# When the GPSIMD queue may begin the first scatter of normalised rows into expert order

A Trainium2 kernel in raw Bass, reviewed for correctness before it was run.

## The reference

~~~python
import numpy as np
import jax
import jax.numpy as jnp
def _softmax(x, axis=-1):
    return jax.nn.softmax(x, axis=axis)
def _gelu(x):
    return jax.nn.gelu(x, approximate=True)
def _silu(x):
    return jax.nn.silu(x)
def _sigmoid(x):
    return jax.nn.sigmoid(x)
def _layernorm(x, axis=-1, eps=1e-05):
    m = jnp.mean(x, axis=axis, keepdims=True)
    v = jnp.var(x, axis=axis, keepdims=True)
    return (x - m) / jnp.sqrt(v + eps)
def _scatter_add(tgt, idx, src, axis=0):
    return tgt.at[idx].add(src)
def _segment_sum(src, seg, n):
    return jax.ops.segment_sum(src, seg, n)
kernel_name = 'mk_flamingo_gated_d1_seqx_r4_4b00b1'
def setup_inputs(seed: int=0):
    np.random.seed(seed)
    _w = jnp.asarray
    def _rec_inputs():
        import jax
        import jax.numpy as jnp
        _rk = jax.random.key(seed)
        x = -0.0002928 + 1 * jax.random.normal(jax.random.fold_in(_rk, 1), (8, 256, 512), jnp.float32)
        _lenS = 256 - jax.random.randint(jax.random.fold_in(_rk, 7), (8,), 0, max(1, 256 // 4) + 1, jnp.int32)
        _lenS2 = 256 - jax.random.randint(jax.random.fold_in(_rk, 8), (8,), 0, max(1, 256 // 4) + 1, jnp.int32)
        fside_S2_0 = -0.00337071 + 1.01897 * jax.random.normal(jax.random.fold_in(_rk, 11), (256,), jnp.float32)
        _ctx_2048P = jax.random.normal(jax.random.fold_in(_rk, 12), (8, 16, 512), jnp.float32)
        _ctx_2048c = jax.random.dirichlet(jax.random.fold_in(_rk, 512), 0.3 * jnp.ones((16,), jnp.float32), (8, 256))
        _ctx_2048t = jnp.einsum('bsk,bkd->bsd', _ctx_2048c, _ctx_2048P)
        _ctx_2048t = _ctx_2048t * jax.lax.rsqrt(jnp.mean(jnp.square(_ctx_2048t)) + 1e-12) * 0.953939
        ctx_2048 = 0.000675642 + 1.00031 * (_ctx_2048t + 0.3 * jax.random.normal(jax.random.fold_in(_rk, 612), (8, 256, 512), jnp.float32))
        _g = jax.random.normal(jax.random.fold_in(_rk, 9001), (2, 1), jnp.float32)
        _g = jnp.sign(_g) * jnp.maximum(jnp.abs(_g), 1.0) + (_g == 0) * 1.0
        g_xattn = _g[0]
        g_ffn = _g[1]
        return (x, fside_S2_0, ctx_2048, g_xattn, g_ffn)
    x, fside_S2_0, ctx_2048, g_xattn, g_ffn = _rec_inputs()
    def _L0_xattn_setup():
        import jax, jax.numpy as jnp
        import numpy as np
        key = jax.random.key(seed)
        ks = jax.random.split(key, 5)
        B, D, L, NH = (2, 256, 512, 8)
        H = D // NH
        return {'v': jax.random.normal(ks[0], (B, D, L), jnp.float32), 'k': jax.random.normal(ks[1], (H, L), jnp.float32) * 0.1, 'bias': jax.random.normal(ks[2], (D,), jnp.float32), 'x1': jax.random.normal(ks[3], (B, D, L), jnp.float32), 'x2': jax.random.normal(ks[4], (B, D, L), jnp.float32), 'num_heads': NH}
    _L0_xattn_all = _L0_xattn_setup()
    _L0_xattn_in = {k: v for k, v in _L0_xattn_all.items() if k in ('k',)}
    del _L0_xattn_all
    def _L0_ffn_setup():
        import jax, jax.numpy as jnp
        import numpy as np
        SEQ, BS, H, I, E = (512, 4, 512, 1024, 8)
        key = jax.random.key(seed)
        ks = jax.random.split(key, 5)
        s = 0.02
        return {'hidden_states': jax.random.normal(ks[0], (SEQ, BS, H), dtype=jnp.float32), 'router_w': jax.random.normal(ks[1], (H, E), dtype=jnp.float32) * s, 'gate_w': jax.random.normal(ks[2], (E, H, I), dtype=jnp.float32) * s, 'up_w': jax.random.normal(ks[3], (E, H, I), dtype=jnp.float32) * s, 'down_w': jax.random.normal(ks[4], (E, I, H), dtype=jnp.float32) * s}
    _L0_ffn_all = _L0_ffn_setup()
    _L0_ffn_in = {k: v for k, v in _L0_ffn_all.items() if k in ('router_w', 'gate_w', 'up_w', 'down_w')}
    del _L0_ffn_all
    return {'x': x, 'fside_S2_0': fside_S2_0, 'ctx_2048': ctx_2048, 'g_xattn': g_xattn, 'g_ffn': g_ffn, 'L0_xattn_k': _L0_xattn_in['k'], 'L0_ffn_router_w': _L0_ffn_in['router_w'], 'L0_ffn_gate_w': _L0_ffn_in['gate_w'], 'L0_ffn_up_w': _L0_ffn_in['up_w'], 'L0_ffn_down_w': _L0_ffn_in['down_w']}
def reference(x, fside_S2_0, ctx_2048, g_xattn, g_ffn, L0_xattn_k, L0_ffn_router_w, L0_ffn_gate_w, L0_ffn_up_w, L0_ffn_down_w):
    import jax
    import jax.numpy as jnp
    def _L0_xattn_ref(v, k, bias, x1, x2, num_heads):
        import jax, jax.numpy as jnp
        import numpy as np
        B, D, L = v.shape
        H = D // num_heads
        fft_size = 2 * L
        vr = v.reshape(B, H, num_heads, L)
        x1r = x1.reshape(B, H, num_heads, L)
        x2r = x2.reshape(B, H, num_heads, L)
        kv = vr[:, :, :, None, :] * x2r[:, :, None, :, :]
        k_f = jnp.fft.rfft(k.astype(jnp.float32), n=fft_size)
        y = jnp.fft.irfft(jnp.fft.rfft(kv, n=fft_size) * k_f[None, :, None, None, :], n=fft_size)[..., :L]
        skip = bias.astype(jnp.float32).reshape(H, num_heads)[None, :, :, None, None]
        y = y + kv * skip
        out = jnp.einsum('bhijl,bhil->bhjl', y, x1r)
        return out.reshape(B, D, L)
    def _L0_ffn_ref(hidden_states, router_w, gate_w, up_w, down_w):
        import jax, jax.numpy as jnp
        import numpy as np
        SEQ, BS, H, I, E = (512, 4, 512, 1024, 8)
        router_logits = jnp.einsum('sbh,he->sbe', hidden_states, router_w)
        routing_indices = jnp.argmax(router_logits, axis=-1)
        routing_weights = jax.nn.sigmoid(jnp.max(router_logits, axis=-1))
        out = jnp.zeros_like(hidden_states)
        for e in range(E):
            mask = (routing_indices == e)[..., None]
            g = jnp.einsum('sbh,hi->sbi', hidden_states, gate_w[e])
            u = jnp.einsum('sbh,hi->sbi', hidden_states, up_w[e])
            y = jnp.einsum('sbi,ih->sbh', jax.nn.silu(g) * u, down_w[e])
            out = out + jnp.where(mask, y, jnp.zeros((), out.dtype))
        return out
    x = x + jnp.tanh(g_xattn[0]) * _L0_xattn_ref(_layernorm(x, axis=-1), L0_xattn_k, fside_S2_0, ctx_2048, ctx_2048, 8)
    x = x + jnp.tanh(g_ffn[0]) * _L0_ffn_ref(_layernorm(x, axis=-1), L0_ffn_router_w, L0_ffn_gate_w, L0_ffn_up_w, L0_ffn_down_w)
    return x
_drawn_inputs = setup_inputs
def setup_inputs(seed=0):
    import zlib
    import numpy as np
    out = dict(_drawn_inputs(seed))
    spreads = {}
    factors = {'L0_ffn_router_w': 4.076,
     'L0_ffn_gate_w': 3.901,
     'L0_ffn_up_w': 3.817,
     'L0_ffn_down_w': 3.818}
    for name, (base, spread) in spreads.items():
        noise = np.random.default_rng([zlib.crc32(name.encode()), seed]).standard_normal(out[name].shape)
        drawn = base * np.exp(spread * noise) if base else spread * noise
        out[name] = jnp.asarray(drawn.astype(out[name].dtype))
    for name, factor in factors.items():
        out[name] = (out[name] * factor).astype(out[name].dtype)
    return out
~~~

## The kernel before

This version passed the check below.

Parts that the change does not touch are left out, as marked.

~~~python
import concourse.bass as bass
from concourse import mybir
from contextlib import ExitStack
def flamingo_layer_kernel(
    nc: bass.Bass,
    x_rows: bass.AP,
    x_back: bass.AP,
    ctx_cols: bass.AP,
    ctx_back: bass.AP,
    skip: bass.AP,
    g_xattn: bass.AP,
    g_ffn: bass.AP,
    k: bass.AP,
    router_w: bass.AP,
    gate_w: bass.AP,
    up_w: bass.AP,
    down_w: bass.AP,
    out: bass.AP,
):
    f32 = mybir.dt.float32
    f32r = mybir.dt.float32r
    i32 = mybir.dt.int32
    bf16 = mybir.dt.bfloat16
    ALU = mybir.AluOpType
    ACT = mybir.ActivationFunctionType
    AX = mybir.AxisListType.X
    P = 128
    G, _, L = x_rows.shape
    H = k.shape[0]
    J = 8
    NB = P // (2 * J)
    LB = L // P
    COL = NB * J * J
    E, _, I = gate_w.shape
    IB = I // P
    TILES = G + E + 1
    G1 = G - 2
    SPARE = 2
    GS = G - 6
    SPACE = G1 + E + SPARE * E
    FILL = 3
    EPS = 1e-5
    ROWS = G * P
    NOBODY = 2 * ROWS
    KPAD = P + L
    ROW = L + 16
    CH = 4
    CW = LB * I // CH
    MW = CH * CW
    kparts = nc.dram_tensor("kparts", [H, 2, KPAD], f32)
    x2_dram = nc.dram_tensor("x2_dram", [G, P, L], f32)
    sorted_x = nc.dram_tensor("sorted_x", [FILL * (G - 2) * P, ROW], f32)
# ... lines 53 to 199 left out
    with ctx:
        def sem(name):
            return ctx.enter_context(nc.semaphore(name))
        psum = [ctx.enter_context(nc.psum_tensor(f"bank{n}", [P, 512], f32)) for n in range(4)]
        pairs = [ctx.enter_context(nc.psum_tensor(f"pair{n}", [P, 1024], f32)) for n in range(2)]
# ... lines 205 to 267 left out
        s_ln1 = sem("s_ln1")
        s_xnc = sem("s_xnc")
        s_zfill = sem("s_zfill")
        s_count_up = sem("s_count_up")
# ... lines 272 to 307 left out
        GATE, UP, DOWN = range(3)
        ROUTE_STEPS = (4, 20, 24, 28, 41)
# ... lines 310 to 312 left out
        def pick_experts(dve, part, a, b):
            n = 0 if part == 0 else ROUTE_STEPS[1]
            V = nc.vector
# ... lines 316 to 346 left out
        def places_first(dve):
            n = ROUTE_STEPS[0]
            V = nc.vector
# ... lines 350 to 376 left out
        def places_last(dve):
            n = ROUTE_STEPS[2]
            V = nc.vector
# ... lines 380 to 390 left out
        def tile_table(dve):
            n = ROUTE_STEPS[3]
            V = nc.vector
# ... lines 394 to 479 left out
        s_out_end = sem("s_out_end")
        FIRST = 5
        def tiles(eng, body):
            eng.wait_ge(s_tab, 1)
            prior = eng.value_load(n_used[0:1, 0:1], min_val=G - 2, max_val=TILES - 2)
            last = eng.value_load(n_used[0:1, 1:2], min_val=G - 1, max_val=TILES - 1)
            body(0)
            with eng.Fori(1, TILES - 1) as t:
                with eng.If(t < last):
                    body(t)
            return last, prior
        def half_of(t, n):
            return t[:, n * (LB // 2):(n + 1) * (LB // 2), :].rearrange("p b t -> p (b t)")
        def flat(t):
            return t[:, :, :].rearrange("p b t -> p (b t)")
        with nc.Block() as block:
            @block.sync
            def _(eng):
                def rows(dram, g):
                    return dram[blk(g), :, :].rearrange("o p n -> (o p) n")
                def load_x(g, u, n):
                    wait(eng, s_xn, g - 1)
                    eng.dma_start(x_in[:, u, :], rows(x_back, g)).then_inc(s_x[u], 16)
                def load_cK(g, u):
                    wait(eng, s_kv, 2 * (g - 1))
                    eng.dma_start(cK[:, u, :], rows(ctx_back, g)).then_inc(s_cK[u], 16)
                def load_cT(g, u):
                    wait(eng, s_p, (g - 1) * 2 * LB)
                    wait(eng, s_skp, g - 1)
                    eng.dma_start(cT[:, u, :], rows(ctx_cols, g)).then_inc(s_c[u], 16)
                def load_t(g, u):
                    wait(eng, s_y, g * 2 * LB - 2 * LB)
                    back = bass.AP(kparts, 4 * g * KPAD + 1, [[1, P], [KPAD, 4], [1, L]])
                    eng.dma_start(strip[u][:, :, :].bitcast(f32), back).then_inc(s_t[u], 16)
                def load_t_first():
                    for hh, done in enumerate((s_tfirst, s_t[0])):
                        back = bass.AP(kparts, 2 * hh * KPAD + 1, [[1, P], [KPAD, 2], [1, L]])
                        eng.dma_start(strip[0][:, 2 * hh:2 * hh + 2, :].bitcast(f32), back).then_inc(done, 16)
                def store_x2(g, u):
                    eng.wait_ge(s_x2, g + 1)
                    eng.dma_start(rows(x2_dram, g), x_res[:, u, :]).then_inc(s_x2st[u], 16)
                def fill_rows(g):
                    eng.dma_start(sorted_x[blk(g - 1, FILL * P), :].rearrange("(k p) n -> p k n", p=P),
                                  fill[:, :].unsqueeze(1).broadcast_to([P, FILL, ROW])).then_inc(s_zfill, 16)
                def stage(g, u, n):
                    if known(g, lambda g: g < G - 2):
                        load_x(g + 2, u, n)
                    if known(g, lambda g: 0 < g < G - 1):
                        load_cK(g + 1, 1 - u)
                    if known(g, lambda g: g > 0):
                        load_cT(g, u)
                    if known(g, lambda g: g < G - 1):
                        load_t(g + 1, 1 - u)
                    if known(g, lambda g: g >= 2):
                        store_x2(g - 2, u)
                        eng.wait_ge(s_x2st[u], 16 * n)
                        eng.wait_ge(s_xn2, g - 1)
                    eng.dma_start(x_res[:, u, :], rows(x_rows, g)).then_inc(s_r[u], 16)
                    if known(g, lambda g: 1 <= g < G - 1):
                        fill_rows(g)
                    if isinstance(g, int) and g == G - 1:
                        eng.wait_ge(s_khi, 2 * G)
                        eng.wait_ge(s_klo, 2 * G)
                        eng.wait_ge(s_skip, 2 * G)
                        load_matrix(eng, GATE, 0)
                        eng.wait_ge(s_y, (G - 1) * 2 * LB)
                        eng.wait_ge(s_att, G - 1)
                        eng.wait_ge(s_xn, G)
                        for c in range(CH):
                            eng.dma_start(up_raw[c][:, :], weight_chunk(UP, 0, c)).then_inc(s_wup[c], 16)
                eng.dma_start(k_raw[:, :], k).then_inc(s_kin, 16)
                load_x(0, 0, 0)
                load_cK(0, 0)
                eng.wait_ge(s_const, 1)
                eng.dma_start(kparts[:, :, 0:P], fill[0:H, 0:2 * P].rearrange("h (s n) -> h s n", s=2))\
                   .then_inc(s_kout, 16)
                load_x(1, 1, 0)
                eng.wait_ge(s_khalf, 1)
                eng.dma_start(kparts[:, 0, P:KPAD], k_hi[:, :].bitcast(f32)).then_inc(s_kout, 16)
                eng.wait_ge(s_kpart, 1)
                eng.dma_start(kparts[:, 1, P:KPAD], k_lo[:, :].bitcast(f32)).then_inc(s_kout, 16)
                eng.wait_ge(s_kout, 48)
                load_t_first()
                load_cT(0, 0)
                load_cK(1, 1)
                eng.wait_ge(s_const, 2)
                stages(eng, stage)
                for g in (G - 2, G - 1):
                    store_x2(g, g % 2)
                eng.wait_ge(s_pos, 2)
                load_matrix(eng, DOWN, 0, GATE, 0)
                load_matrix(eng, GATE, 1, DOWN, 0)
                load_matrix(eng, UP, 1, GATE, 1)
                def load_three(q, before, q_before):
                    load_matrix(eng, GATE, q + 2, before, q_before)
                    load_matrix(eng, UP, q + 2, GATE, q + 2)
                    load_matrix(eng, DOWN, q + 1, UP, q + 2)
                load_three(0, UP, 1)
                with eng.Fori(1, E - 2) as q:
                    load_three(q, DOWN, q)
                load_matrix(eng, DOWN, E - 1, DOWN, E - 2)
                for u in range(2):
                    eng.wait_ge(s_x2st[u], 16 * (G // 2))
            @block.gpsimd
            def _(eng):
                nc.gpsimd.memset(fill[:, 0:L], 0.0).then_inc(s_const, 1)
                nc.gpsimd.memset(fill[:, L:ROW], float(NOBODY)).then_inc(s_const, 1)
                nc.gpsimd.memset(ident[:, :], 0.0).then_inc(s_const, 1)
                nc.gpsimd.memset(ones[:, :], 1.0).then_inc(s_const, 1)
                nc.gpsimd.memset(ones_b[:, :], 1.0).then_inc(s_const, 1)
                eng.wait_ge(s_const, 5)
                nc.gpsimd.affine_select(out=ident[:, :], in_=ident[:, :], compare_op=ALU.not_equal, fill=1.0,
                                        base=0, pattern=[[-1, P]], channel_multiplier=1).then_inc(s_const, 1)
                nc.gpsimd.affine_select(out=flip[:, :], in_=fill[:, 0:P], compare_op=ALU.not_equal, fill=1.0,
                                        base=1 - P, pattern=[[1, P]], channel_multiplier=1).then_inc(s_const, 1)
                nc.gpsimd.affine_select(out=upper_b[:, :], in_=ones_b[:, :], compare_op=ALU.is_gt, fill=0.0,
                                        base=0, pattern=[[1, P]], channel_multiplier=-1).then_inc(s_const, 1)
                nc.gpsimd.affine_select(out=upto[:, :, :], in_=ones[:, :].rearrange("p (a b) -> p a b", b=E),
                                        compare_op=ALU.is_ge, fill=0.0, base=0, pattern=[[1, E], [-1, E]],
                                        channel_multiplier=0).then_inc(s_const, 1)
                nc.gpsimd.affine_select(out=ahead[:, :, :], in_=ones[:, :].rearrange("p (a b) -> p a b", b=E),
                                        compare_op=ALU.is_gt, fill=0.0, base=0, pattern=[[1, E], [-1, E]],
                                        channel_multiplier=0).then_inc(s_const, 1)
                for t, base0, stride in ((e_minus, 1 - E, 1), (bounds, 0, P), (iota_t, 0, 1)):
                    nc.gpsimd.iota(t[:, :], pattern=[[stride, t.shape[1]]], base=base0, channel_multiplier=0,
                                   allow_small_or_imprecise_dtypes=True).then_inc(s_const, 1)
                nc.gpsimd.iota(xn_all[:, :, L:L + 1], pattern=[[P, G]], base=0, channel_multiplier=1,
                               allow_small_or_imprecise_dtypes=True).then_inc(s_const, 1)
                nc.gpsimd.memset(hot[:, G1:G + 1, :], 0.0).then_inc(s_const, 1)
                nc.gpsimd.memset(xn_rows[:, G * (L + 1):], 0.0).then_inc(s_const, 1)
                eng.wait_ge(s_kpart, 1)
                nc.gpsimd.iota(count_up[:, :], pattern=[[1, P]], base=0, channel_multiplier=0,
                               allow_small_or_imprecise_dtypes=True).then_inc(s_count_up, 1)
                def skip_first(g, u, hh):
                    h = 2 * g + hh
                    eng.wait_ge(s_kv, h + 1)
                    wait(eng, s_skw, g - 1)
                    v = vc[:, u, :].rearrange("p (a r) -> p a r", r=2 * J)[:, :, hh * J:(hh + 1) * J]
                    same = kv[:, hh, :].rearrange("p (a d) -> p a d", d=J * J)[:, :, ::J + 1]
                    s_g = skip_b[:, blk(g, 2 * J)][:, hh * J:(hh + 1) * J]
                    nc.gpsimd.tensor_tensor(v, same, s_g.unsqueeze(1).broadcast_to([P, LB * NB, J]), ALU.mult)\
                        .then_inc(s_skip, 1)
                def kv_low(g, u, hh):
                    h = 2 * g + hh
                    eng.wait_ge(s_khi, h + 1)
                    if hh == 0:
                        wait(eng, s_add2, g - 2)
                    wait(eng, s_y, (h - 3) * LB)
                    nc.gpsimd.tensor_tensor(kv_lo[u][:, hh, :], kv[:, hh, :], kv_hi[u][:, hh, :].bitcast(f32),
                                            ALU.subtract).then_inc(s_klo, 1)
                def second_low():
                    some = slice(LB * COL // 2, LB * COL)
                    eng.wait_ge(s_khi, 2)
                    nc.gpsimd.tensor_tensor(kv_lo[0][:, 1, some], kv[:, 1, some],
                                            kv_hi[0][:, 1, some].bitcast(f32), ALU.subtract).then_inc(s_klo, 1)
                def skip_last(g, u, n):
                    eng.wait_ge(s_skc, g + 1)
                    eng.wait_ge(s_c[u], 16 * (n + 1))
                    wait(eng, s_att, g - 1)
                    nc.gpsimd.tensor_tensor(
                        prod[u][:, J, :].rearrange("p (a h j) -> p a h j", h=2, j=J),
                        cT[:, u, :].rearrange("p (a h j) -> p a h j", h=2, j=J),
                        skip_w[:, u, :, :].unsqueeze(3).broadcast_to([P, LB * NB, 2, J]), ALU.mult)\
                        .then_inc(s_skp, 1)
                def add_pairs(g, u):
                    eng.wait_ge(s_p, (g + 1) * 2 * LB)
                    nc.gpsimd.tensor_tensor(prod[u][:, 0:J // 2, :], prod[u][:, 0:J // 2, :],
                                            prod[u][:, J // 2:J, :], ALU.add).then_inc(s_add, 1)
                def add_half_pairs(g, u, hh):
                    eng.wait_ge(s_p, g * 2 * LB + (hh + 1) * LB)
                    terms = prod[u][:, 0:J, :].rearrange("p i (a r) -> p i a r", r=2 * J)[:, :, :, hh * J:(hh + 1) * J]
                    nc.gpsimd.tensor_tensor(terms[:, 0:J // 2], terms[:, 0:J // 2], terms[:, J // 2:J], ALU.add)\
                        .then_inc(s_add, 1)
                def before_conv(g, u):
                    for hh in range(2):
                        if isinstance(g, int) and g == 0 and hh == 0:
                            eng.wait_ge(s_small, 32)
                            eng.wait_ge(s_klo, 1)
                        skip_first(g, u, hh)
                        if isinstance(g, int) and g == 0:
                            if hh == 1:
                                second_low()
                        else:
                            kv_low(g, u, hh)
                        if isinstance(g, int) and g == 1 and hh == 0:
                            add_half_pairs(0, 0, 0)
                def stage(g, u, n):
                    if isinstance(g, int) and g == 1:
                        add_half_pairs(0, 0, 1)
                    elif known(g, lambda g: g >= 2):
                        add_pairs(g - 1, 1 - u)
                    if known(g, lambda g: g >= 1):
                        skip_last(g - 1, 1 - u, n - 1 + u)
                    if known(g, lambda g: g < G - 1):
                        before_conv(g + 1, 1 - u)
                before_conv(0, 0)
                stages(eng, stage)
                skip_last(G - 1, 1, G // 2 - 1)
                add_half_pairs(G - 1, 1, 0)
                eng.wait_ge(s_pos, 1)
                eng.wait_ge(s_xnc, G1 + 1)
                eng.wait_ge(s_zfill, 16 * (G - 2))
                scatter(eng, range(G1))
                eng.wait_ge(s_pos, 2)
                eng.wait_ge(s_xnc, G)
                scatter(eng, range(G1, G))
                one = ones[:, 0:1]
                def after(place, *waits):
                    for s, value in waits:
                        wait(eng, s, value)
                    nc.gpsimd.tensor_tensor(mark_pool[:, place:place + 1], one, one, ALU.mult)
                def low_x(t):
                    eng.wait_ge(s_xT, t + 1)
                    if not isinstance(t, int):
                        nc.gpsimd.tensor_tensor(flat(xT_lo), xT_raw[:, :], flat(xT_hi).bitcast(f32),
                                                ALU.subtract).then_inc(s_xlo, 1)
                    wait(eng, s_held, t)
                    nc.gpsimd.tensor_tensor(id_next[:, :], xs[:, L:L + 1], one, ALU.mult).then_inc(s_next, 1)
                def out_rows(t):
                    eng.wait_ge(s_ys, t + 1)
                    eng.wait_ge(s_x2s, 16 * (t + 1))
                    nc.gpsimd.tensor_tensor(ys[:, :], ys[:, :], x2s[:, :], ALU.add).then_inc(s_yadd, 1)
                    after(1, (s_yadd, t + 1))
                    nc.gpsimd.indirect_dma_start(
                        out=out.rearrange("g p n -> (g p) n"),
                        out_offset=bass.IndirectOffsetOnAxis(ap=id_rows[:, 0:1], axis=0),
                        in_=ys[:, :], in_offset=None, bounds_check=ROWS - 1, oob_is_err=False).then_inc(s_out, 16)
                def tile(t):
                    eng.wait_ge(s_next, t + 1)
                    nc.gpsimd.tensor_tensor(id_held[:, :], id_next[:, :], one, ALU.mult).then_inc(s_held, 1)
                    if not isinstance(t, int):
                        eng.wait_ge(s_silu, t + 1)
                        eng.wait_ge(s_upc, t + 1)
                        nc.gpsimd.tensor_tensor(hid[:, :], hid[:, :], mid[:, :], ALU.mult).then_inc(s_hid, 1)
                    low_x(t + 1)
                    if known(t, lambda t: t > 0):
                        out_rows(t - 1)
                    eng.wait_ge(s_hT, t + 1)
                    nc.gpsimd.tensor_tensor(flat(hT_lo), mid[:, :], flat(hT_hi).bitcast(f32), ALU.subtract)\
                        .then_inc(s_hlo, 1)
                    after(0, (s_held, t + 1), (s_out, 16 * t))
                    nc.gpsimd.tensor_copy(id_rows[:, :], id_held[:, :]).then_inc(s_ids, 1)
                    after(2, (s_ids, t + 1))
                    nc.gpsimd.indirect_dma_start(
                        out=x2s[:, :], out_offset=None, in_=x2_dram[:, :, :].rearrange("g p n -> (g p) n"),
                        in_offset=bass.IndirectOffsetOnAxis(ap=id_rows[:, 0:1], axis=0),
                        bounds_check=ROWS - 1, oob_is_err=False).then_inc(s_x2s, 16)
                eng.wait_ge(s_log, G)
                nc.gpsimd.memset(x2s[:, :], 0.0).then_inc(s_clean, 1)
                eng.wait_ge(s_clean, 1)
                for u in range(2):
                    eng.wait_ge(s_x2st[u], 16 * (G // 2))
                eng.wait_ge(s_id_first, 16)
                nc.gpsimd.tensor_tensor(id_next[:, :], id_first[:, 0:1], one, ALU.mult).then_inc(s_next, 1)
                last, prior = tiles(eng, tile)
                after(0, (s_next, last + 1), (s_ready[DOWN], E * CH))
                nc.gpsimd.tensor_copy(id_end[:, :], id_next[:, :]).then_inc(s_id_end, 1)
                nc.gpsimd.memset(x2s_end[:, :], 0.0).then_inc(s_id_end, 1)
                eng.wait_ge(s_id_end, 2)
                nc.gpsimd.indirect_dma_start(
                    out=x2s_end[:, :], out_offset=None, in_=x2_dram[:, :, :].rearrange("g p n -> (g p) n"),
                    in_offset=bass.IndirectOffsetOnAxis(ap=id_end[:, 0:1], axis=0),
                    bounds_check=ROWS - 1, oob_is_err=False).then_inc(s_x2s_end, 16)
                out_rows(prior)
                eng.wait_ge(s_ys_end, 1)
                nc.gpsimd.indirect_dma_start(
                    out=out.rearrange("g p n -> (g p) n"),
                    out_offset=bass.IndirectOffsetOnAxis(ap=id_end[:, 0:1], axis=0),
                    in_=ys_end[:, :], in_offset=None, bounds_check=ROWS - 1, oob_is_err=False).then_inc(s_out_end, 16)
                eng.wait_ge(s_out, 16 * last)
                eng.wait_ge(s_out_end, 16)
            @block.scalar
            def _(act):
                def root1(g):
                    act.wait_ge(s_var1, g + 1)
                    nc.scalar.activation(sd1[:, :], ve1[:, :], ACT.Sqrt).then_inc(s_sd1, 1)
                def norm(dst, src, rs, nb, done):
                    nc.scalar.activation(dst, src, ACT.Identity, bias=nb[:, 0:1], scale=rs[:, 0:1]).then_inc(done, 1)
                def norm1(g, u):
                    act.wait_ge(s_nb1, g + 1)
                    wait(act, s_vtr, g)
                    norm(xn[:, :], x_in[:, u, :], rs1, nb1, s_xn)
                def norm2(g, u):
                    act.wait_ge(s_nb2, g + 1)
                    wait(act, s_x2tr, g - 1)
                    wait(act, s_xnc, g - 1)
                    norm(xn2[:, u, :], x_res[:, u, :], rs2, nb2, s_xn2)
                def xn2_out(g, u):
                    act.wait_ge(s_xn2, g + 1)
                    nc.scalar.activation(xn_all[:, blk(g), 0:L].rearrange("p o n -> p (o n)"), xn2[:, u, :],
                                         ACT.Copy).then_inc(s_xnc, 1)
                def k_high():
                    act.wait_ge(s_kin, 16)
                    nc.scalar.activation(k_hi[:, :], k_raw[:, :], ACT.Copy).then_inc(s_khalf, 1)
                def kv_high(g, u, hh):
                    h = 2 * g + hh
                    act.wait_ge(s_kv, h + 1)
                    wait(act, s_y, (h - 3) * LB)
                    nc.scalar.activation(kv_hi[u][:, hh, :], kv[:, hh, :], ACT.Copy).then_inc(s_khi, 1)
                def logits_out(g):
                    act.wait_ge(s_log, g + 1)
                    if known(g, lambda g: g < G - 2):
                        act.wait_ge(s_skf, g + 3)
                    nc.scalar.activation(logits[:, blk(g), :].rearrange("p o e -> p (o e)"), log_bank, ACT.Copy)\
                        .then_inc(s_logc, 1)
                def skip_out(g, u):
                    act.wait_ge(s_skf, g + 1)
                    wait(act, s_skp, g - 1)
                    nc.scalar.activation(skip_w[:, u, :, :].rearrange("p a h -> p (a h)"), skip_bank, ACT.Copy)\
                        .then_inc(s_skc, 1)
                def root2(g):
                    act.wait_ge(s_var2, g + 1)
                    nc.scalar.activation(sd2[:, :], ve2[:, :], ACT.Sqrt).then_inc(s_sd2, 1)
                def xn2T_out(g):
                    act.wait_ge(s_x2tr, g + 1)
                    wait(act, s_log, g)
                    nc.scalar.activation(xn2T[:, :, :].rearrange("p b t -> p (b t)"), x2T_bank, ACT.Copy)\
                        .then_inc(s_xn2T, 1)
                def stage(g, u, n):
                    more = known(g, lambda g: g < G - 1)
                    before = known(g, lambda g: g >= 1)
                    if known(g, lambda g: g >= 2):
                        xn2T_out(g - 2)
                    if more:
                        kv_high(g + 1, 1 - u, 0)
                    if known(g, lambda g: g >= 2):
                        logits_out(g - 2)
                    skip_out(g, u)
                    if more:
                        kv_high(g + 1, 1 - u, 1)
                    if known(g, lambda g: g < G - 2):
                        root1(g + 2)
                        norm1(g + 2, u)
                    if isinstance(g, int) and g == G - 1:
                        act.wait_ge(s_y, (G - 1) * 2 * LB)
                        first_high_parts(act, GATE, range(2))
                    if before:
                        root2(g - 1)
                        norm2(g - 1, 1 - u)
                        xn2_out(g - 1, 1 - u)
                    if isinstance(g, int) and g == G - 1:
                        first_high_parts(act, GATE, range(2, CH))
                act.dma_start(skip_b[:, :], bass.AP(skip.tensor, 0, [[0, P], [1, G * 2 * J]])).then_inc(s_small, 16)
                k_high()
                act.dma_start(router[:, :, :], router_w.rearrange("(b p) e -> p b e", p=P)).then_inc(s_small, 16)
                act.dma_start(tanh_x[:, :], bass.AP(g_xattn.tensor, 0, [[0, P], [1, 1]])).then_inc(s_gates, 16)
                root1(0)
                norm1(0, 0)
                act.dma_start(tanh_f[:, :], bass.AP(g_ffn.tensor, 0, [[0, P], [1, 1]])).then_inc(s_gates, 16)
                root1(1)
                norm1(1, 1)
                for hh in range(2):
                    for n, (outer, done) in enumerate(((s_kv0, s_khi0), (s_kv, s_khi))):
                        some = slice(n * LB * COL // 2, (n + 1) * LB * COL // 2)
                        act.wait_ge(outer, hh + 1)
                        nc.scalar.activation(kv_hi[0][:, hh, some], kv[:, hh, some], ACT.Copy).then_inc(done, 1)
                act.wait_ge(s_gates, 32)
                nc.scalar.activation(tanh_x[:, :], tanh_x[:, :], ACT.Tanh).then_inc(s_tanh, 1)
                nc.scalar.activation(tanh_f[:, :], tanh_f[:, :], ACT.Tanh).then_inc(s_tanh, 1)
                stages(act, stage)
                xn2T_out(G - 2)
                logits_out(G - 2)
                act.wait_ge(s_y, G * 2 * LB)
                first_high_parts(act, UP, range(CH))
                root2(G - 1)
                norm2(G - 1, 1)
                xn2T_out(G - 1)
                xn2_out(G - 1, 1)
                logits_out(G - 1)
                nc.scalar.activation(mark_act[:, :], ones[:, 0:1], ACT.Silu)
                for n, (turned, done) in enumerate(((s_xtr0, s_xT0), (s_xtr, s_xT))):
                    act.wait_ge(turned, 1)
                    nc.scalar.activation(half_of(xT_hi_first, n), picked[n][:, 0:L // 2], ACT.Copy)\
                        .then_inc(done, 1)
                def load(t):
                    if not isinstance(t, int) or t > 1:
                        act.wait_ge(s_next, t)
                    at = at_one[0:1, 0:1] if isinstance(t, int) and t == 1 else tile_at[0:1, blk(t)]
                    place = bass.ds(act.value_load(at, min_val=0,
                                                   max_val=(FILL * (G - 2) - 1) * P), P)
                    act.dma_start(xs[:, :], sorted_x[place, 0:L + 1]).then_inc(s_xs, 16)
                def x_parts(t):
                    act.wait_ge(s_xtr, t + 1)
                    nc.scalar.activation(flat(xT_hi), x_bank[:, :], ACT.Copy)
                    wait(act, s_xlo, t)
                    nc.scalar.activation(xT_raw[:, :], x_bank[:, :], ACT.Copy).then_inc(s_xT, 1)
                def out_tile(t):
                    act.wait_ge(s_down, t + 1)
                    wait(act, s_out, 16 * t)
                    nc.scalar.activation(ys[:, :], out_bank[:, :], ACT.Copy, scale=tanh_f[:, 0:1]).then_inc(s_ys, 1)
                def tile(t):
                    if not isinstance(t, int):
                        act.wait_ge(s_gate, t + 1)
                        nc.scalar.activation(hid[:, :], gate_bank[:, :], ACT.Silu).then_inc(s_silu, 1)
                    if isinstance(t, int):
                        act.wait_ge(s_xtr, 2)
                        nc.scalar.activation(flat(xT_hi), x_bank[:, :], ACT.Copy).then_inc(s_xT, 1)
                        act.wait_ge(s_hid, 1)
                        nc.scalar.activation(mark_act[:, :], ones[:, 0:1], ACT.Copy).then_inc(s_upc, 1)
                    else:
                        act.wait_ge(s_up, t + 1)
# ... lines 881 to 1129 left out
            def _(pe):
# ... lines 1131 to 1293 left out
                def tile(t):
# ... lines 1295 to 1311 left out
                    turn_hid()
                pe.wait_ge(s_xnc, GS)
                pe.wait_ge(s_p, (2 * G - 1) * LB + 2)
                take(range(2))
# ... lines 1316 to 1350 left out
_NAMES = {
# ... lines 1352 to 1355 left out
def kernel(**inputs):
# ... lines 1357 to 1374 left out
    for name, a in arrays.items():
        arrays[name] = a = np.ascontiguousarray(a)
        args.append(nc.dram_tensor(name, a.shape, mb.dt.from_np(a.dtype), kind="ExternalInput").ap())
    args.append(nc.dram_tensor("out", arrays["x_rows"].shape, mb.dt.float32, kind="ExternalOutput").ap())
# ... lines 1379 to 1382 left out
~~~

## The change

After the attention stages, GPSIMD scatters the normalised token rows of the first G1 = 6 blocks to their expert positions in `sorted_x`, and later those of the last two blocks. The change sets the first scatter's wait on `s_xnc` to G1, the number of blocks that this scatter sends. The scatter and the waits behind it on the same queue can then start without holding for the copy of the seventh block.

~~~diff
--- before.py
+++ after.py
@@ -676,9 +676,9 @@
                 stages(eng, stage)
                 skip_last(G - 1, 1, G // 2 - 1)
                 add_half_pairs(G - 1, 1, 0)
                 eng.wait_ge(s_pos, 1)
-                eng.wait_ge(s_xnc, G1 + 1)
+                eng.wait_ge(s_xnc, G1)
                 eng.wait_ge(s_zfill, 16 * (G - 2))
                 scatter(eng, range(G1))
                 eng.wait_ge(s_pos, 2)
                 eng.wait_ge(s_xnc, G)
~~~

## The check

The check is the build for the chip, then a run in the instruction-level simulator with its race detector on. The run must end, and the outputs must be finite and agree with the reference within bounds. The ways it can end:

A. it passes
B. a data race: two accesses to the same memory (SBUF, PSUM or DRAM) that nothing orders, a PSUM bank conflict among them
C. a semaphore race: a wait that different increments can meet, or an increment or clear that is not ordered with a wait and can change what the wait sees
D. deadlock or hang: instructions wait on each other for ever, whether the build finds the cycle, the simulator stops, or the run times out
E. NaN or inf turns up in an output or on the way
F. wrong values: finite, but they differ from the reference by more than the check allows
G. a read of memory that was never written or still holds another tile's data, or an access out of bounds
H. the build refuses the kernel: no space, an operand or instruction that the hardware rules do not allow, or a check of the builder such as low-precision accumulation
I. the chip stops the program with an error

## The review, before the run

The shape constants are G = 8, G1 = 6, L = 512, LB = 4 and ROW = L + 16 = 528. Only one wait changes, so the question is what the first `scatter(eng, range(G1))` reads and whether six increments of `s_xnc` cover it.

**Increments.** ACT's `xn2_out(g)` writes `xn_all[:, blk(g), 0:L]` and raises `s_xnc` by one, in order for g = 0..7. A value of 6 means blocks 0..5 are complete. A value of 7 adds block 6, whose copy is issued in ACT's stage 7 after `root2(6)` and `norm2(6)`. Both the old and new thresholds are reached, as is the later `eng.wait_ge(s_xnc, G)`. The lower threshold creates no new wait cycle.

**Footprint of a scattered row.** This place deserves the least trust. The body of `scatter` and the declarations of `xn_all` and `xn_rows` are not shown, but other lines fix the geometry.
- The id column is `xn_all[:, :, L:L + 1]`, and the tail starts at `xn_rows[:, G * (L + 1):]`. Blocks are therefore L + 1 = 513 columns apart.
- Rows of `sorted_x` are ROW = 528 wide. A full-row scatter takes 528 source columns per token, 15 more than a block holds.
- `memset(xn_rows[:, G * (L + 1):], 0.0)` has a purpose only if block 7's row runs past its own end into that tail.

Block 5 therefore covers columns 2565 to 3092, while block 6 begins at 3078. The scatter of block 5 reads columns 3078..3092, the first 15 values of block 6. `xn2_out(6)` writes those columns, so the old `G1 + 1` counted the neighbour as well. The second call is consistent with this: it waits for all G copies, and block 7 overruns only into the zeroed tail.

With `s_xnc >= 6`, that wait no longer orders ACT's write of block 6 before the DMA's read.

**Could another wait order it?**
- `s_pos >= 1` comes from routing the first six blocks. It should need logits 0..5, and `logits_out(5)` precedes `xn2_out(6)` in ACT's stage 7.
- `add_half_pairs(G - 1, 1, 0)` waits for `s_p >= 60`. This places the scatter after the first four products of stage 7, but that is not an edge from ACT's copy of block 6.
- A DVE wait on `s_xn2 >= 7` would order only `norm2(6)`, which precedes the copy on ACT.
- `s_zfill` is raised by SP's fills, whose visible waits do not include block 6's copy.
- A hidden edge is possible. If DVE waits before `s_pos` for an ACT result issued after `xn2_out(6)`, such as gate chunks 2..3 from `first_high_parts`, the copy would be ordered. No shown line does this.

The architecture overview in the Trainium skill says engines synchronise only through semaphores, so queue timing cannot replace the missing edge.

**Consequence.** The 15 extra values land in columns 513..527 of `sorted_x`. The loads take `sorted_x[place, 0:L + 1]`, so the visible consumer never uses them. Wrong output values are unlikely. The likely report is an unordered SBUF read and write. If the DMA ran early enough, it would instead read block 6 before its first write.

**Checked and safe.**
- Columns 0..511 of blocks 0..5 are covered by six increments.
- The id column and tail are written earlier on GPSIMD, and the change does not touch their ordering.
- The zero fill of `sorted_x` is still held by `s_zfill >= 16 * 6`, matching `fill_rows` for g = 1..6.
- The second scatter still waits for `s_pos >= 2` and `s_xnc >= 8`.
- PSUM banks, shapes, dtypes and numerics are unchanged.

A: 17%, B: 71%, C: 1%, D: 1%, E: 2%, F: 2%, G: 5%, H: 0.5%, I: 0.5%

Forecast: B

## The result

The version failed with a data race.

~~~text
RaceCondition: Single-core race (core 0)
WRITE(xn_rows_109) without proper synchronization with prior op READ(xn_rows_109) that updates s_scat to 224, but this WRITE only waited on s_scat >= 0. The prior op is SDMA packets on SWDGE queue 0 (qPoolDynamic) engines 0,1,2,3,4,5,6,7,8,9,10,11,12,13,14,15 (#13 on engine 0).
Prior Instruction I-825 :  PL DMACopy out=[dt.float32@sorted_x_set:[[528, 5376], [1, 528]]] in=[dt.float32@xn_rows_109_set+6669:[[8223, 128], [1, 528]], dt.int32@pos_60_set+13:[[16, 128], [1, 1]], R[Pool_last_index_823]] queue=qPoolDynamic mode=Copy oob_is_err=True cce_op=AluOpType.bypass single_packet=False ant_dge_precooked=False  update:S[s_scat]+=16
Current Instruction I-1235 : ACT Activation wait:S[s_xn2]>=15 out=[dt.float32@xn_rows_109_set+7182:[[8223, 128], [1, 512]]] in=[dt.float32@xn2_152_set:[[1024, 128], [1, 512]], 0, 1, 0] func=ActivationFunctionType.Copy  update:S[s_xnc]++1
~~~

## The repair

A later version passed the same check. Against the failing version:

~~~diff
--- before.py
+++ after.py
@@ -673,19 +673,21 @@
                     if known(g, lambda g: g < G - 1):
                         before_conv(g + 1, 1 - u)
                 before_conv(0, 0)
                 stages(eng, stage)
                 skip_last(G - 1, 1, G // 2 - 1)
                 add_half_pairs(G - 1, 1, 0)
                 eng.wait_ge(s_pos, 1)
                 eng.wait_ge(s_xnc, G1)
                 eng.wait_ge(s_zfill, 16 * (G - 2))
-                scatter(eng, range(G1))
+                scatter(eng, range(G1 - 1))
+                eng.wait_ge(s_xnc, G1 + 1)
+                scatter(eng, range(G1 - 1, G1))
                 eng.wait_ge(s_pos, 2)
                 eng.wait_ge(s_xnc, G)
                 scatter(eng, range(G1, G))
                 one = ones[:, 0:1]
                 def after(place, *waits):
                     for s, value in waits:
                         wait(eng, s, value)
                     nc.gpsimd.tensor_tensor(mark_pool[:, place:place + 1], one, one, ALU.mult)
                 def low_x(t):
~~~

## Why

The constants first. `out` holds 8 × 256 rows and `ROWS = G * P`, so G = 16 and `G1 = G - 2` is 14. A block of `xn_rows` takes L + 1 = 513 columns, while a row of `sorted_x` takes `ROW = L + 16` = 528. The message agrees: the partition pitch of `xn_rows` is 8223 = 16 × 513 + 15.

**The overlap.** One scatter takes 528 source columns, 15 more than its block holds. I-825 starts at 6669 = 13 × 513, so it sends block 13, the last of `range(G1)`, and reads columns 6669 to 7196. It raises `s_scat` to 224 = 14 × 16, which makes it the fourteenth scatter. I-1235 is ACT's `xn2_out(14)`. It waits for `s_xn2` >= 15 and writes 512 columns from 7182 = 14 × 513. The two share columns 7182 to 7196.

**The missing edge.** `eng.wait_ge(s_xnc, G1)` lets GPSIMD go on once `s_xnc` is 14, when the copies of blocks 0 to 13 are done. The fifteenth increment is the one that I-1235 itself makes. The old `G1 + 1` waited for exactly that copy. Without it, GPSIMD can issue the scatter of block 13 before ACT writes block 14, and ACT does not wait for the scatter either: "this WRITE only waited on s_scat >= 0". The checker names the DMA's read as the prior operation and ACT's write as the unordered one.

Only one of the fourteen scatters is at fault. For blocks 0 to 12 the overrun falls in a block no later than 13, and 14 increments cover it. Blocks 14 and 15 still wait for `eng.wait_ge(s_xnc, G)`; block 15 overruns into the zeroed tail.

**The repair.** `scatter(eng, range(G1 - 1))` keeps under the early wait only the thirteen blocks that 14 increments cover. `eng.wait_ge(s_xnc, G1 + 1)` then holds `scatter(eng, range(G1 - 1, G1))` until the copy of block 14 is complete, so the write comes before the read through a semaphore. This is a cure, since the missing edge now exists. All of the repair's lines belong to it. Restoring the single old wait also removes the race, as the version before the change passed, but it holds all fourteen scatters back.

The run stopped at the race, so it does not show what the 15 overlapping values were when the DMA read them, or whether the outputs would have agreed. Nor does any run show whether the earlier start saves time.

## On a chip

By the code shown and the checker's report, nothing orders the two on a chip either, so the DMA could pick up old or half-updated values in those 15 columns. They land in columns 513 to 527 of `sorted_x`, and the load `sorted_x[place, 0:L + 1]` takes only columns 0 to 512, so the output would probably stay right unless something else reads them; not run.

## The review in hindsight

The review forecast B and had the cause. The deciding step was to compare the 513-column spacing of the blocks with the 528-column row of `sorted_x`, and to use the memset of the 15-column tail as evidence that a scatter reads past its block.

One real flaw is "The shape constants are G = 8, G1 = 6". `out` has 8 × 256 rows and `ROWS = G * P` with P = 128, which gives G = 16 and G1 = 14. The paragraph under The change has the same slip: its 6 blocks are 14, and its seventh block is the fifteenth. The numbered places are therefore wrong: the pair is block 13 and the copy of block 14, at columns 7182 to 7196, not block 5 and block 6 at 3078 to 3092. Likewise the `s_p` wait is for 124, not 60, and the `s_zfill` wait is for 16 × 14. The argument survives because the overrun of 15 columns and the one missing increment do not depend on G.

## What to carry to other kernels

When a wait count is lowered to the number of items an operation names, work out the bytes each access really covers. A row read wider than the item's pitch also reads the start of the next item, so the count must include that neighbour's writer unless something else orders the two. A memset of a small tail after the last item can be a sign of such an overrun. If only the last item of a group needs the extra increment, split the group and put the longer wait before that item alone.
